# A change to a kernel

A Trainium2 kernel in Tile for eight cores. Each change is traced through the code before it is run; then its result is given, and at the end why.

## The inputs

From the reference program:

~~~python
kernel_name = 'mk_adj_preln_d2_adj_r2_e06740'
~~~

The reference program's inputs, by name, type and shape, before any split over the cores:

~~~text
x: bfloat16 [16, 512, 256]
adj: bfloat16 [16, 512, 512]
nodemask: bfloat16 [16, 512]
L0_gnn_Wq_w: bfloat16 [256, 256]
L0_gnn_Wq_b: bfloat16 [256]
L0_gnn_Wk_w: bfloat16 [256, 256]
L0_gnn_Wk_b: bfloat16 [256]
L0_gnn_Wv_w: bfloat16 [256, 256]
L0_gnn_Wv_b: bfloat16 [256]
L1_gnn_Wqk: bfloat16 [256, 512]
L1_gnn_Wv: bfloat16 [256, 256]
~~~

## The kernel

This version passes the check below.

~~~python
import concourse.bass as bass
from concourse import mybir
from concourse.libnrt import (
    PhysicalAddress,
    get_dma_mask_from_physical,
    logical_to_physical_core_id,
)
from concourse.masks import make_identity
BF = mybir.dt.bfloat16
F32 = mybir.dt.float32
ACT = mybir.ActivationFunctionType
ALU = mybir.AluOpType
AX = mybir.AxisListType
ENG = mybir.EngineType
NB = 2
N = 512
D = 256
T = 4
P = 128
CH = [2, 4]
def input_shard_spec():
    ax = ("core_a", "core_b", "hbm")
    return {
        "x": (ax, None, None),
        "adj": (ax, None, None),
        "nodemask": (ax, None),
    }
def kernel(tc, ins, outs):
    nc = tc.nc
    out = outs[0]
    with (
        tc.sbuf_pool(name="const", bufs=1) as cp,
        tc.sbuf_pool(name="big", bufs=1) as bp,
        tc.sbuf_pool(name="work", bufs=2) as wp,
        tc.psum_pool(name="ptr", bufs=2) as ptr,
        tc.psum_pool(name="pmm", bufs=3) as pmm,
        tc.psum_pool(name="pv", bufs=1) as pv,
        tc.psum_pool(name="psm", bufs=1) as psm,
    ):
        nc.scalar.preload_act_table_set("natural_log_exp_and_others")
        xs, adjs = [], []
        for b in range(NB):
            xs.append(bp.tile([P, T, D], BF, name=f"x{b}"))
            adjs.append(bp.tile([P, T, N], BF, name=f"adj{b}"))
        wq = cp.tile([P, 2, D], BF, name="wq")
        wk = cp.tile([P, 2, D], BF, name="wk")
        wv = cp.tile([P, 2, D], BF, name="wv")
        wqk1 = cp.tile([P, 2, 2 * D], BF, name="wqk1")
        g1 = cp.tile([P, 2, D], BF, name="g1")
        wv1 = cp.tile([P, 2, D], BF, name="wv1")
        bq = cp.tile([P, 2], BF, name="bq")
        bvb = cp.tile([P, D], BF, name="bvb")
        mask = cp.tile([P, NB, T], BF, name="mask")
        def load_x(b):
            nc.sync.dma_start(out=xs[b][:], in_=ins["x"][b].rearrange("(p t) d -> p t d", t=T))
        def load_adj(b):
            nc.sync.dma_start(out=adjs[b][:], in_=ins["adj"][b].rearrange("(p t) j -> p t j", t=T))
        load_x(0)
        nc.sync.dma_start(out=wq[:], in_=ins["L0_gnn_Wq_w"][:, :].rearrange("(b p) d -> p b d", p=P))
        nc.sync.dma_start(out=wk[:], in_=ins["L0_gnn_Wk_w"][:, :].rearrange("(b p) d -> p b d", p=P))
        nc.sync.dma_start(out=bq[:], in_=ins["L0_gnn_Wq_b"][:].rearrange("(b p) -> p b", p=P))
        nc.sync.dma_start(out=wv[:], in_=ins["L0_gnn_Wv_w"][:, :].rearrange("(b p) d -> p b d", p=P))
        nc.sync.dma_start(out=wqk1[:], in_=ins["L1_gnn_Wqk"][:, :].rearrange("(p b) o -> p b o", b=2))
        load_adj(0)
        load_x(1)
        load_adj(1)
        nc.sync.dma_start(out=wv1[:], in_=ins["L1_gnn_Wv"][:, :].rearrange("(p b) o -> p b o", b=2))
        ident = cp.tile([P, P], F32, name="ident")
        make_identity(nc, ident[:])
        identb = cp.tile([P, P], BF, name="identb")
        make_identity(nc, identb[:])
        nc.gpsimd.dma_start(out=bvb[:], in_=ins["L0_gnn_Wv_b"][:].unsqueeze(0).to_broadcast([P, D]))
        nc.gpsimd.dma_start(out=mask[:], in_=ins["nodemask"][:, :].rearrange("b (p t) -> p b t", t=T))
        eps = cp.tile([P, 1], F32, name="eps")
        nc.vector.memset(eps[:], 1e-5)
        ones = cp.tile([P, P], F32, name="ones")
        nc.gpsimd.memset(ones[:], 1.0)
        vs = [cp.tile([P, T, D + 2], BF, name=f"vs{b}") for b in range(NB)]
        for b in range(NB):
            nc.gpsimd.memset(vs[b][:, :, D:], 1.0)
        maskf = cp.tile([P, NB, T], F32, name="maskf")
        nc.gpsimd.tensor_copy(maskf[:], mask[:])
        mscale = cp.tile([P, NB, T], F32, name="mscale")
        nc.gpsimd.tensor_scalar(mscale[:], mask[:], 1.0 / 16.0, 0.0, ALU.mult, ALU.add)
        mine = [[bp.tile([P, T // CH[b], D], BF, name=f"mine{b}{c}") for c in range(CH[b])] for b in range(NB)]
        recv = [[bp.tile([P, 7, T // CH[b], D], BF, name=f"recv{b}{c}") for c in range(CH[b])] for b in range(NB)]
        def mine_t(b, t):
            k = T // CH[b]
            return mine[b][t // k][:, t % k, :]
        G = cp.tile([P, 2, 2, P], BF, name="G")
        u = cp.tile([P, 2], F32, name="u")
        wvT = cp.tile([P, 2, D], BF, name="wvT")
        wT = cp.tile([P, 2, 2, P, 2], BF, name="wT")
        def warm(n):
            pw = psm.tile([P, P], F32, tag="sm", name="pwarm")
            for _ in range(n):
                nc.tensor.matmul(pw[:], identb[:], identb[:])
        def prep0():
            pg = pmm.tile([P, 2, D], F32, tag="mm", name="pg")
            for a in range(2):
                for o in range(2):
                    nc.tensor.matmul(pg[:, a, :], wq[:, o, a::2], wk[:, o, :], start=o == 0, stop=o == 1)
            nc.scalar.copy(G[:], pg[:].rearrange("p a (k b) -> p a b k", b=2))
            pu = psm.tile([P, 2], F32, tag="sm", name="pu")
            for a in range(2):
                for o in range(2):
                    nc.tensor.matmul(pu[:, a:a + 1], wk[:, o, a::2], bq[:, o:o + 1], start=o == 0, stop=o == 1)
            nc.scalar.copy(u[:], pu[:])
        def prepv():
            pw = ptr.tile([P, 2, P], F32, tag="tr", name="pw")
            for o in range(2):
                nc.tensor.transpose(pw[:, o, :], wv[:, o, :].bitcast(F32), ident[:])
            nc.scalar.copy(wvT[:], pw[:].rearrange("p o k -> p (o k)").bitcast(BF).rearrange("p (k a) -> p a k", a=2))
        def prep1a():
            pt = ptr.tile([P, 2, 2, P], F32, tag="tr", name="pt")
            for qk in range(2):
                for e in range(2):
                    nc.tensor.transpose(pt[:, qk, e, :], wqk1[:, e, qk * D:(qk + 1) * D].bitcast(F32), ident[:])
            nc.scalar.copy(wT[:].rearrange("p q e k a -> p (q e k a)"), pt[:].rearrange("p q e k -> p (q e k)").bitcast(BF))
        def prep1b():
            pg = pmm.tile([P, 2, D], F32, tag="mm", name="pg1")
            for a in range(2):
                for o in range(2):
                    nc.tensor.matmul(pg[:, a, :], wT[:, 0, a, :, o], wT[:, 1, :, :, o].rearrange("p e k -> p k e"), start=o == 0, stop=o == 1)
            nc.scalar.copy(g1[:], pg[:])
        def tiles(shape, dt, name):
            return [bp.tile(shape, dt, name=f"{name}{b}") for b in range(NB)]
        hna = tiles([P, T, D], BF, "hna")
        hTa = tiles([P, N, 2], BF, "hTa")
        xb = tiles([P, T, D], F32, "xb")
        yT = tiles([P, 2, N], BF, "yT")
        aT = tiles([P, 2, N, 2], BF, "aT")
        pr = tiles([P, 2, N, 2], BF, "pr")
        x1 = tiles([P, T, D], F32, "x1")
        hnb = tiles([P, T, D], BF, "hnb")
        hTb = tiles([P, N, 2], BF, "hTb")
        hm = tiles([P, T, D], BF, "hm")
        qs = tiles([P, T, D], F32, "qs")
        wl = tiles([P, T], F32, "wl")
        mv = [[bp.tile([P, T, 2], F32, name=f"mv{k}{b}") for b in range(NB)] for k in range(2)]
        rs = [[bp.tile([P, T], F32, name=f"rs{k}{b}") for b in range(NB)] for k in range(2)]
        def stat(k, b, src, t):
            st = wp.tile([P, 6], F32, name="st", bufs=4)
            nc.vector.bn_stats(st[:], src[:, t, :])
            nc.vector.bn_aggr(mv[k][b][:, t, :], st[:])
        def rstd(k, b, t0, t1):
            nc.scalar.activation(rs[k][b][:, t0:t1], mv[k][b][:, t0:t1, 1], ACT.Ln, bias=eps[:])
            nc.scalar.activation(rs[k][b][:, t0:t1], rs[k][b][:, t0:t1], ACT.Exp, scale=-0.5)
        def norm(k, b, src, dst, t, eng):
            eng.tensor_scalar(dst[:, t, :], src[:, t, :], mv[k][b][:, t, 0:1], rs[k][b][:, t:t + 1], ALU.subtract, ALU.mult)
        def transpose_relu(hn, hT, split):
            for half in range(2):
                if half == 0 or split:
                    ph = ptr.tile([P, N], F32, tag="tr", name="ph")
                for t in (2 * half, 2 * half + 1):
                    nc.tensor.transpose(ph[:, t * P:(t + 1) * P], hn[:, t, :].bitcast(F32), ident[:])
                if split:
                    cols = slice(half * N // 2, (half + 1) * N // 2)
                    dst = hT[:, cols, :].rearrange("p n a -> p (n a)")
                    if half == 0:
                        nc.scalar.activation(dst, ph[:, cols].bitcast(BF), ACT.Relu)
                    else:
                        nc.vector.tensor_scalar(dst, ph[:, cols].bitcast(BF), 0.0, 0.0, ALU.max, ALU.add)
            if not split:
                nc.scalar.activation(hT[:].rearrange("p n a -> p (n a)"), ph[:].bitcast(BF), ACT.Relu)
        def add_bias(b):
            nc.gpsimd.tensor_tensor(xb[b][:], xs[b][:], bvb[:].unsqueeze(1).to_broadcast([P, T, D]), ALU.add)
        def adj_t(b, s):
            pa = ptr.tile([P, N], F32, tag="tr", name="pa")
            for t in range(T):
                nc.tensor.transpose(pa[:, t * P:(t + 1) * P], adjs[b][:, t, :].bitcast(F32)[:, s::2], ident[:])
            nc.vector.tensor_copy(aT[b][:, s].rearrange("p n a -> p (n a)"), pa[:].bitcast(BF))
        def proj_y(b):
            for bb in range(2):
                py = pmm.tile([P, N], F32, tag="mm", name="py")
                for a in range(2):
                    nc.tensor.matmul(py[:], G[:, a, bb, :], hTa[b][:, :, a], start=a == 0, stop=a == 1)
                nc.scalar.activation(yT[b][:, bb, :], py[:], ACT.Identity, bias=u[:, bb:bb + 1])
        def proj_v(b):
            for half in range(2):
                pvv = pmm.tile([P, 2, D], F32, tag="mm", name="pvv")
                for k in range(2):
                    t = half * 2 + k
                    for a in range(2):
                        nc.tensor.matmul(pvv[:, k, :], hTa[b][:, t * P:(t + 1) * P, a], wvT[:, a, :], start=a == 0, stop=a == 1)
                nc.scalar.copy(vs[b][:, half * 2:half * 2 + 2, :D], pvv[:])
        def score(b, s):
            ex = wp.tile([P, N, 2], BF, name="ex")
            for c in range(2):
                tk = 2 * s + c
                ps = pmm.tile([P, N], F32, tag="mm", name="ps")
                for a in range(2):
                    nc.tensor.matmul(ps[:], hTa[b][:, tk * P:(tk + 1) * P, a], yT[b][:, a, :], start=a == 0, stop=a == 1)
                nc.scalar.activation(ex[:, :, c], ps[:], ACT.Exp)
            nc.vector.tensor_tensor(pr[b][:, s], ex[:], aT[b][:, s], ALU.mult)
        def attend(b, t):
            po = pmm.tile([P, D + 2], F32, tag="mm", name="po")
            for tk in range(T):
                nc.tensor.matmul(po[:, :D + 1], pr[b][:, tk // 2, t * P:(t + 1) * P, tk % 2], vs[b][:, tk, :D + 1], start=tk == 0, stop=tk == T - 1)
            rd = wp.tile([P, 1], F32, name="rd")
            nc.vector.reciprocal(rd[:], po[:, D:D + 1])
            nc.vector.scalar_tensor_tensor(x1[b][:, t, :], po[:, :D], rd[:], xb[b][:, t, :], ALU.mult, ALU.add)
            stat(1, b, x1[b], t)
        def masked(b, t):
            nc.gpsimd.tensor_scalar(hm[b][:, t, :], hnb[b][:, t, :], 0.0, maskf[:, b, t:t + 1], ALU.max, ALU.mult)
        def proj_q(b, half):
            pq = pmm.tile([P, 2, D], F32, tag="mm", name="pq")
            for k in range(2):
                t = half * 2 + k
                for a in range(2):
                    nc.tensor.matmul(pq[:, k, :], hTb[b][:, t * P:(t + 1) * P, a], g1[:, a, :], start=a == 0, stop=a == 1)
            nc.scalar.copy(qs[b][:, half * 2:half * 2 + 2, :], pq[:])
        def agg(b, t):
            pa = pmm.tile([P, D], F32, tag="mm", name="pagg")
            for tj in range(T):
                nc.tensor.matmul(pa[:], aT[b][:, tj // 2, t * P:(t + 1) * P, tj % 2], hm[b][:, tj, :], start=tj == 0, stop=tj == T - 1)
            junk = wp.tile([P, D], BF, name="junk")
            nc.vector.scalar_tensor_tensor(junk[:], qs[b][:, t, :], mscale[:, b, t:t + 1], pa[:], ALU.mult, ALU.mult, accum_out=wl[b][:, t:t + 1])
        def proj_v2(b):
            v2 = pv.tile([P, T, D], F32, name="v2")
            for t in range(T):
                for a in range(2):
                    nc.tensor.matmul(v2[:, t, :], hTb[b][:, t * P:(t + 1) * P, a], wv1[:, a, :], start=a == 0, stop=a == 1)
            return v2
        def node_softmax(b):
            w = wl[b]
            mx = wp.tile([P, 1], BF, name="mx")
            nc.vector.tensor_reduce(mx[:], w[:], AX.X, ALU.max)
            pm = psm.tile([P, P], F32, tag="sm", name="pm")
            nc.tensor.matmul(pm[:], mx[:].to_broadcast([P, P]), identb[:])
            gm = wp.tile([P, 1], F32, name="gm")
            nc.vector.tensor_reduce(gm[:], pm[:], AX.X, ALU.max, negate=True)
            es = wp.tile([P, T], F32, name="es")
            sm = wp.tile([P, 1], F32, name="sm1")
            nc.scalar.activation(es[:], w[:], ACT.Exp, bias=gm[:], accum_out=sm[:])
            pt = psm.tile([P, 1], F32, tag="sm", name="ptot")
            nc.tensor.matmul(pt[:], ones[:], sm[:])
            ri = wp.tile([P, 1], F32, name="ri")
            nc.vector.reciprocal(ri[:], pt[:])
            nc.vector.tensor_scalar(es[:], es[:], ri[:], 0.0, ALU.mult, ALU.add)
            return es
        def final(b, v2, es, order):
            for t, who in order:
                if who == "v":
                    nc.vector.scalar_tensor_tensor(mine_t(b, t), v2[:, t, :], es[:, t:t + 1], x1[b][:, t, :], ALU.mult, ALU.add)
                else:
                    tmp = wp.tile([P, D], F32, name="tmp")
                    nc.scalar.mul(tmp[:], v2[:, t, :], es[:, t:t + 1])
                    nc.gpsimd.tensor_tensor(mine_t(b, t), tmp[:], x1[b][:, t, :], ALU.add)
        def ship(cc, sems, b):
            k = T // CH[b]
            for arm in tc.SwitchCoreId([ENG.Pool, ENG.SP], n=256):
                rank = arm.logical % 8
                base = arm.logical - rank
                zero = logical_to_physical_core_id(base, arm.node_id_4)
                if rank:
                    pa = PhysicalAddress.from_phys(zero, node_id=arm.node_id_4)
                    for c in range(CH[b]):
                        cc.remote_dma(
                            recv[b][c][:, rank - 1], mine[b][c][:], remote_sem=sems[c], pid=pa.pnc, routing_id=pa.rid,
                            dma_engine_mask=get_dma_mask_from_physical(arm.pa.phys, zero),
                        )
                else:
                    total = 0
                    for r in range(1, 8):
                        src = logical_to_physical_core_id(base + r, arm.node_id_4)
                        total += bin(get_dma_mask_from_physical(src, zero)).count("1")
                    cc.wait_entry_barrier(synchronizes=[recv[b][c][:] for c in range(CH[b])])
                    dst = out[:, :, :].rearrange("(r b) (p t) d -> b p r t d", b=NB, t=T)[b]
                    for c in range(CH[b]):
                        nc.sync.dma_start(out=dst[:, 0, c * k:(c + 1) * k], in_=mine[b][c][:])
                    for c in range(CH[b]):
                        cc.wait_inc(sems[c], total, acquire=[recv[b][c][:]])
                        nc.sync.dma_start(out=dst[:, 1:, c * k:(c + 1) * k], in_=recv[b][c][:])
        with tc.collective(
            replica_groups=[list(range(8))],
            shared_outs=[recv[b][c][:] for b in range(NB) for c in range(CH[b])],
            sems=sum(CH),
        ) as cc, tc.manual_schedule(engines={ENG.PE, ENG.Activation, ENG.DVE, ENG.Pool}):
            warm(20)
            for t in range(T):
                stat(0, 0, xs[0], t)
                if t == 1:
                    rstd(0, 0, 0, 2)
            rstd(0, 0, 2, 4)
            prep0()
            prepv()
            for t in range(T):
                norm(0, 0, xs[0], hna[0], t, nc.vector)
            prep1a()
            transpose_relu(hna[0], hTa[0], True)
            add_bias(0)
            proj_y(0)
            for t in range(T):
                stat(0, 1, xs[1], t)
            adj_t(0, 0)
            rstd(0, 1, 0, 4)
            prep1b()
            proj_v(0)
            adj_t(0, 1)
            for t in range(T):
                norm(0, 1, xs[1], hna[1], t, nc.vector)
            score(0, 0)
            score(0, 1)
            transpose_relu(hna[1], hTa[1], False)
            add_bias(1)
            adj_t(1, 0)
            adj_t(1, 1)
            attend(0, 0)
            attend(0, 1)
            proj_y(1)
            rstd(1, 0, 0, 2)
            attend(0, 2)
            attend(0, 3)
            for t in (0, 1):
                norm(1, 0, x1[0], hnb[0], t, nc.vector)
            rstd(1, 0, 2, 4)
            proj_v(1)
            for t in (2, 3):
                norm(1, 0, x1[0], hnb[0], t, nc.vector)
            for t in range(T):
                masked(0, t)
            score(1, 0)
            transpose_relu(hnb[0], hTb[0], False)
            score(1, 1)
            proj_q(0, 0)
            attend(1, 0)
            attend(1, 1)
            proj_q(0, 1)
            rstd(1, 1, 0, 2)
            attend(1, 2)
            attend(1, 3)
            agg(0, 0)
            for t in (0, 1):
                norm(1, 1, x1[1], hnb[1], t, nc.vector)
            agg(0, 1)
            rstd(1, 1, 2, 4)
            for t in (2, 3):
                norm(1, 1, x1[1], hnb[1], t, nc.vector)
            agg(0, 2)
            agg(0, 3)
            for t in range(T):
                masked(1, t)
            transpose_relu(hnb[1], hTb[1], True)
            v20 = proj_v2(0)
            es0 = node_softmax(0)
            proj_q(1, 0)
            proj_q(1, 1)
            final(0, v20, es0, [(0, "v"), (1, "v"), (3, "a"), (2, "v")])
            agg(1, 0)
            agg(1, 1)
            ship(cc, cc.sems[:CH[0]], 0)
            agg(1, 2)
            agg(1, 3)
            v21 = proj_v2(1)
            es1 = node_softmax(1)
            final(1, v21, es1, [(3, "a"), (0, "v"), (1, "v"), (2, "v")])
            ship(cc, cc.sems[CH[0]:], 1)
~~~

## The check

Each version is built for the chip and then run in the instruction-level simulator with its race detector on. The run must end, and the outputs must be finite and agree with the reference within bounds. A version can fail by a data race, a semaphore race, a deadlock, NaN or inf, wrong values, a read of memory that it has not written, or a refusal by the build. The simulator fills memory that was never written with NaN and refuses most reads of bytes that still belong to an earlier tile. Tile gives a tile its slot at its first write; tiles of one tag take their slots in the order in which the code first writes them, while other ready work may be reordered; a deadlock over slots is found when the kernel is built.

## Change 1, to the kernel above

~~~diff
--- before.py
+++ after.py
@@ -55,29 +55,39 @@
             nc.sync.dma_start(out=xs[b][:], in_=ins["x"][b].rearrange("(p t) d -> p t d", t=T))
         def load_adj(b):
             nc.sync.dma_start(out=adjs[b][:], in_=ins["adj"][b].rearrange("(p t) j -> p t j", t=T))
-        load_x(0)
+        ones = cp.tile([P, N], BF, name="ones")
+        nc.vector.memset(ones[:], 1.0)
+        for hf in range(2):
+            nc.sync.dma_start(out=xs[0][:, 2 * hf:2 * hf + 2], in_=ins["x"][0].rearrange("(p t) d -> p t d", t=T)[:, 2 * hf:2 * hf + 2])
         nc.sync.dma_start(out=wq[:], in_=ins["L0_gnn_Wq_w"][:, :].rearrange("(b p) d -> p b d", p=P))
         nc.sync.dma_start(out=wk[:], in_=ins["L0_gnn_Wk_w"][:, :].rearrange("(b p) d -> p b d", p=P))
-        nc.sync.dma_start(out=bq[:], in_=ins["L0_gnn_Wq_b"][:].rearrange("(b p) -> p b", p=P))
         nc.sync.dma_start(out=wv[:], in_=ins["L0_gnn_Wv_w"][:, :].rearrange("(b p) d -> p b d", p=P))
-        nc.sync.dma_start(out=wqk1[:], in_=ins["L1_gnn_Wqk"][:, :].rearrange("(p b) o -> p b o", b=2))
         load_adj(0)
         load_x(1)
+        nc.sync.dma_start(out=wqk1[:], in_=ins["L1_gnn_Wqk"][:, :].rearrange("(p b) o -> p b o", b=2))
         load_adj(1)
         nc.sync.dma_start(out=wv1[:], in_=ins["L1_gnn_Wv"][:, :].rearrange("(p b) o -> p b o", b=2))
         ident = cp.tile([P, P], F32, name="ident")
         make_identity(nc, ident[:])
         identb = cp.tile([P, P], BF, name="identb")
         make_identity(nc, identb[:])
+        nc.gpsimd.dma_start(out=bq[:], in_=ins["L0_gnn_Wq_b"][:].rearrange("(b p) -> p b", p=P))
         nc.gpsimd.dma_start(out=bvb[:], in_=ins["L0_gnn_Wv_b"][:].unsqueeze(0).to_broadcast([P, D]))
         nc.gpsimd.dma_start(out=mask[:], in_=ins["nodemask"][:, :].rearrange("b (p t) -> p b t", t=T))
         eps = cp.tile([P, 1], F32, name="eps")
         nc.vector.memset(eps[:], 1e-5)
-        ones = cp.tile([P, P], F32, name="ones")
-        nc.gpsimd.memset(ones[:], 1.0)
+        onesf = cp.tile([P, P], F32, name="onesf")
+        nc.gpsimd.memset(onesf[:], 1.0)
+        cmat = cp.tile([P, 2, D], BF, name="cmat")
+        nc.gpsimd.memset(cmat[:], -1.0 / D)
+        for o in range(2):
+            blk = cmat[:, o, o * P:(o + 1) * P]
+            nc.gpsimd.affine_select(out=blk, in_=blk, compare_op=ALU.not_equal, fill=1.0 - 1.0 / D, base=0, pattern=[[-1, P]], channel_multiplier=1)
+        mcol = cp.tile([P, 1], BF, name="mcol")
+        nc.gpsimd.memset(mcol[:], 1.0 / D)
         vs = [cp.tile([P, T, D + 2], BF, name=f"vs{b}") for b in range(NB)]
         for b in range(NB):
-            nc.gpsimd.memset(vs[b][:, :, D:], 1.0)
+            nc.gpsimd.memset(vs[b][:, :, D:D + 1], 1.0)
         maskf = cp.tile([P, NB, T], F32, name="maskf")
         nc.gpsimd.tensor_copy(maskf[:], mask[:])
         mscale = cp.tile([P, NB, T], F32, name="mscale")
@@ -89,28 +99,34 @@
             return mine[b][t // k][:, t % k, :]
         G = cp.tile([P, 2, 2, P], BF, name="G")
         u = cp.tile([P, 2], F32, name="u")
-        wvT = cp.tile([P, 2, D], BF, name="wvT")
+        wvT = cp.tile([P, 2, D + 2], BF, name="wvT")
         wT = cp.tile([P, 2, 2, P, 2], BF, name="wT")
-        def warm(n):
-            pw = psm.tile([P, P], F32, tag="sm", name="pwarm")
+        def warm(n, cols=N):
+            pw = psm.tile([P, cols], F32, tag="sm", name="pwarm")
             for _ in range(n):
-                nc.tensor.matmul(pw[:], identb[:], identb[:])
+                nc.tensor.matmul(pw[:], ones[:, :P], ones[:, :cols])
         def prep0():
             pg = pmm.tile([P, 2, D], F32, tag="mm", name="pg")
             for a in range(2):
                 for o in range(2):
                     nc.tensor.matmul(pg[:, a, :], wq[:, o, a::2], wk[:, o, :], start=o == 0, stop=o == 1)
-            nc.scalar.copy(G[:], pg[:].rearrange("p a (k b) -> p a b k", b=2))
             pu = psm.tile([P, 2], F32, tag="sm", name="pu")
             for a in range(2):
                 for o in range(2):
                     nc.tensor.matmul(pu[:, a:a + 1], wk[:, o, a::2], bq[:, o:o + 1], start=o == 0, stop=o == 1)
+            nc.scalar.copy(G[:], pg[:].rearrange("p a (k b) -> p a b k", b=2))
             nc.scalar.copy(u[:], pu[:])
         def prepv():
-            pw = ptr.tile([P, 2, P], F32, tag="tr", name="pw")
-            for o in range(2):
-                nc.tensor.transpose(pw[:, o, :], wv[:, o, :].bitcast(F32), ident[:])
-            nc.scalar.copy(wvT[:], pw[:].rearrange("p o k -> p (o k)").bitcast(BF).rearrange("p (k a) -> p a k", a=2))
+            pw = pmm.tile([P, 2, D], F32, tag="mm", name="pw")
+            for a in range(2):
+                for o in range(2):
+                    nc.tensor.matmul(pw[:, a, :], wv[:, o, a::2], cmat[:, o, :], start=o == 0, stop=o == 1)
+            pm = psm.tile([P, 2], F32, tag="sm", name="pwm")
+            for a in range(2):
+                for o in range(2):
+                    nc.tensor.matmul(pm[:, a:a + 1], wv[:, o, a::2], mcol[:], start=o == 0, stop=o == 1)
+            nc.scalar.copy(wvT[:, :, :D], pw[:])
+            nc.scalar.copy(wvT[:, :, D], pm[:])
         def prep1a():
             pt = ptr.tile([P, 2, 2, P], F32, tag="tr", name="pt")
             for qk in range(2):
@@ -132,22 +148,33 @@
         aT = tiles([P, 2, N, 2], BF, "aT")
         pr = tiles([P, 2, N, 2], BF, "pr")
         x1 = tiles([P, T, D], F32, "x1")
-        hnb = tiles([P, T, D], BF, "hnb")
+        x1c = tiles([P, T, D], BF, "x1c")
         hTb = tiles([P, N, 2], BF, "hTb")
         hm = tiles([P, T, D], BF, "hm")
         qs = tiles([P, T, D], F32, "qs")
         wl = tiles([P, T], F32, "wl")
-        mv = [[bp.tile([P, T, 2], F32, name=f"mv{k}{b}") for b in range(NB)] for k in range(2)]
+        mv = tiles([P, T, 2], F32, "mv")
         rs = [[bp.tile([P, T], F32, name=f"rs{k}{b}") for b in range(NB)] for k in range(2)]
-        def stat(k, b, src, t):
-            st = wp.tile([P, 6], F32, name="st", bufs=4)
-            nc.vector.bn_stats(st[:], src[:, t, :])
-            nc.vector.bn_aggr(mv[k][b][:, t, :], st[:])
-        def rstd(k, b, t0, t1):
-            nc.scalar.activation(rs[k][b][:, t0:t1], mv[k][b][:, t0:t1, 1], ACT.Ln, bias=eps[:])
-            nc.scalar.activation(rs[k][b][:, t0:t1], rs[k][b][:, t0:t1], ACT.Exp, scale=-0.5)
-        def norm(k, b, src, dst, t, eng):
-            eng.tensor_scalar(dst[:, t, :], src[:, t, :], mv[k][b][:, t, 0:1], rs[k][b][:, t:t + 1], ALU.subtract, ALU.mult)
+        ssq = tiles([P, T], F32, "ssq")
+        mxb = tiles([P, T], F32, "mxb")
+        mx1 = tiles([P, T], F32, "mx1")
+        mr = tiles([P, T], F32, "mr")
+        msr = tiles([P, T], F32, "msr")
+        mb = cp.tile([P, 2], F32, name="mb")
+        bvc = cp.tile([P, D], F32, name="bvc")
+        def stats(b, ts):
+            sts = []
+            for t in ts:
+                st = wp.tile([P, 6], F32, name="st", bufs=8)
+                nc.vector.bn_stats(st[:], xs[b][:, t, :])
+                sts.append(st)
+            for t, st in zip(ts, sts):
+                nc.vector.bn_aggr(mv[b][:, t, :], st[:])
+        def rstd(b, t0, t1):
+            nc.scalar.activation(rs[0][b][:, t0:t1], mv[b][:, t0:t1, 1], ACT.Ln, bias=eps[:])
+            nc.scalar.activation(rs[0][b][:, t0:t1], rs[0][b][:, t0:t1], ACT.Exp, scale=-0.5)
+        def norm(b, t):
+            nc.vector.tensor_scalar(hna[b][:, t, :], xs[b][:, t, :], mv[b][:, t, 0:1], rs[0][b][:, t:t + 1], ALU.subtract, ALU.mult)
         def transpose_relu(hn, hT, split):
             for half in range(2):
                 if half == 0 or split:
@@ -163,8 +190,18 @@
                         nc.vector.tensor_scalar(dst, ph[:, cols].bitcast(BF), 0.0, 0.0, ALU.max, ALU.add)
             if not split:
                 nc.scalar.activation(hT[:].rearrange("p n a -> p (n a)"), ph[:].bitcast(BF), ACT.Relu)
+        def center_bias():
+            st = wp.tile([P, 6], F32, name="st", bufs=8)
+            nc.vector.bn_stats(st[:], bvb[:])
+            nc.vector.bn_aggr(mb[:], st[:])
+            nc.vector.tensor_scalar(bvc[:], bvb[:], mb[:, 0:1], 0.0, ALU.subtract, ALU.add)
         def add_bias(b):
-            nc.gpsimd.tensor_tensor(xb[b][:], xs[b][:], bvb[:].unsqueeze(1).to_broadcast([P, T, D]), ALU.add)
+            neg = wp.tile([P, T], F32, name="neg")
+            nc.gpsimd.tensor_scalar(neg[:], mv[b][:, :, 0], -1.0, 0.0, ALU.mult, ALU.add)
+            for t in range(T):
+                nc.gpsimd.tensor_scalar(xb[b][:, t, :], xs[b][:, t, :], neg[:, t:t + 1], 1.0, ALU.add, ALU.mult)
+            nc.gpsimd.tensor_tensor(xb[b][:], xb[b][:], bvc[:].unsqueeze(1).to_broadcast([P, T, D]), ALU.add)
+            nc.gpsimd.tensor_scalar(mxb[b][:], mv[b][:, :, 0], mb[:, 0:1], 1.0, ALU.add, ALU.mult)
         def adj_t(b, s):
             pa = ptr.tile([P, N], F32, tag="tr", name="pa")
             for t in range(T):
@@ -182,8 +219,13 @@
                 for k in range(2):
                     t = half * 2 + k
                     for a in range(2):
-                        nc.tensor.matmul(pvv[:, k, :], hTa[b][:, t * P:(t + 1) * P, a], wvT[:, a, :], start=a == 0, stop=a == 1)
+                        nc.tensor.matmul(pvv[:, k, :], hTa[b][:, t * P:(t + 1) * P, a], wvT[:, a, :D], start=a == 0, stop=a == 1)
                 nc.scalar.copy(vs[b][:, half * 2:half * 2 + 2, :D], pvv[:])
+            pvm = psm.tile([P, T], F32, tag="sm", name="pvm")
+            for t in range(T):
+                for a in range(2):
+                    nc.tensor.matmul(pvm[:, t:t + 1], hTa[b][:, t * P:(t + 1) * P, a], wvT[:, a, D:D + 1], start=a == 0, stop=a == 1)
+            nc.scalar.copy(vs[b][:, :, D + 1], pvm[:])
         def score(b, s):
             ex = wp.tile([P, N, 2], BF, name="ex")
             for c in range(2):
@@ -196,13 +238,25 @@
         def attend(b, t):
             po = pmm.tile([P, D + 2], F32, tag="mm", name="po")
             for tk in range(T):
-                nc.tensor.matmul(po[:, :D + 1], pr[b][:, tk // 2, t * P:(t + 1) * P, tk % 2], vs[b][:, tk, :D + 1], start=tk == 0, stop=tk == T - 1)
+                nc.tensor.matmul(po[:], pr[b][:, tk // 2, t * P:(t + 1) * P, tk % 2], vs[b][:, tk, :], start=tk == 0, stop=tk == T - 1)
+            return po
+        def residual(b, t, po):
             rd = wp.tile([P, 1], F32, name="rd")
             nc.vector.reciprocal(rd[:], po[:, D:D + 1])
-            nc.vector.scalar_tensor_tensor(x1[b][:, t, :], po[:, :D], rd[:], xb[b][:, t, :], ALU.mult, ALU.add)
-            stat(1, b, x1[b], t)
+            nc.vector.scalar_tensor_tensor(x1c[b][:, t, :], po[:, :D], rd[:], xb[b][:, t, :], ALU.mult, ALU.add)
+            nc.vector.scalar_tensor_tensor(mx1[b][:, t:t + 1], po[:, D + 1:D + 2], rd[:], mxb[b][:, t:t + 1], ALU.mult, ALU.add)
+            nc.gpsimd.tensor_scalar(x1[b][:, t, :], x1c[b][:, t, :], mx1[b][:, t:t + 1], 1.0, ALU.add, ALU.mult)
+        def square(b, t):
+            sq = wp.tile([P, D], BF, name="sq")
+            nc.scalar.activation(sq[:], x1c[b][:, t, :], ACT.Square, accum_out=ssq[b][:, t:t + 1])
+        def scales(b):
+            r = rs[1][b]
+            nc.scalar.activation(r[:], ssq[b][:], ACT.Ln, bias=eps[:], scale=1.0 / D)
+            nc.scalar.activation(r[:], r[:], ACT.Exp, scale=-0.5)
+            nc.vector.tensor_tensor(mr[b][:], r[:], maskf[:, b, :], ALU.mult)
+            nc.gpsimd.tensor_tensor(msr[b][:], r[:], mscale[:, b, :], ALU.mult)
         def masked(b, t):
-            nc.gpsimd.tensor_scalar(hm[b][:, t, :], hnb[b][:, t, :], 0.0, maskf[:, b, t:t + 1], ALU.max, ALU.mult)
+            nc.vector.tensor_scalar(hm[b][:, t, :], x1c[b][:, t, :], 0.0, mr[b][:, t:t + 1], ALU.max, ALU.mult)
         def proj_q(b, half):
             pq = pmm.tile([P, 2, D], F32, tag="mm", name="pq")
             for k in range(2):
@@ -214,38 +268,47 @@
             pa = pmm.tile([P, D], F32, tag="mm", name="pagg")
             for tj in range(T):
                 nc.tensor.matmul(pa[:], aT[b][:, tj // 2, t * P:(t + 1) * P, tj % 2], hm[b][:, tj, :], start=tj == 0, stop=tj == T - 1)
+            return pa
+        def weigh(b, t, pa):
             junk = wp.tile([P, D], BF, name="junk")
-            nc.vector.scalar_tensor_tensor(junk[:], qs[b][:, t, :], mscale[:, b, t:t + 1], pa[:], ALU.mult, ALU.mult, accum_out=wl[b][:, t:t + 1])
+            nc.vector.scalar_tensor_tensor(junk[:], qs[b][:, t, :], msr[b][:, t:t + 1], pa[:], ALU.mult, ALU.mult, accum_out=wl[b][:, t:t + 1])
         def proj_v2(b):
-            v2 = pv.tile([P, T, D], F32, name="v2")
-            for t in range(T):
-                for a in range(2):
-                    nc.tensor.matmul(v2[:, t, :], hTb[b][:, t * P:(t + 1) * P, a], wv1[:, a, :], start=a == 0, stop=a == 1)
+            v2 = []
+            for half in range(2):
+                pvh = pv.tile([P, 2, D], F32, name=f"v2{half}")
+                for k in range(2):
+                    t = 2 * half + k
+                    for a in range(2):
+                        nc.tensor.matmul(pvh[:, k, :], hTb[b][:, t * P:(t + 1) * P, a], wv1[:, a, :], start=a == 0, stop=a == 1)
+                v2 += [pvh[:, 0, :], pvh[:, 1, :]]
             return v2
-        def node_softmax(b):
-            w = wl[b]
+        def soft0(b):
             mx = wp.tile([P, 1], BF, name="mx")
-            nc.vector.tensor_reduce(mx[:], w[:], AX.X, ALU.max)
+            nc.vector.tensor_reduce(mx[:], wl[b][:], AX.X, ALU.max)
             pm = psm.tile([P, P], F32, tag="sm", name="pm")
             nc.tensor.matmul(pm[:], mx[:].to_broadcast([P, P]), identb[:])
+            return pm
+        def soft1(b, pm):
             gm = wp.tile([P, 1], F32, name="gm")
             nc.vector.tensor_reduce(gm[:], pm[:], AX.X, ALU.max, negate=True)
             es = wp.tile([P, T], F32, name="es")
             sm = wp.tile([P, 1], F32, name="sm1")
-            nc.scalar.activation(es[:], w[:], ACT.Exp, bias=gm[:], accum_out=sm[:])
+            nc.scalar.activation(es[:], wl[b][:], ACT.Exp, bias=gm[:], accum_out=sm[:])
             pt = psm.tile([P, 1], F32, tag="sm", name="ptot")
-            nc.tensor.matmul(pt[:], ones[:], sm[:])
+            nc.tensor.matmul(pt[:], onesf[:], sm[:])
+            nc.vector.tensor_tensor(es[:], es[:], rs[1][b][:], ALU.mult)
+            return es, pt
+        def soft2(es, pt):
             ri = wp.tile([P, 1], F32, name="ri")
             nc.vector.reciprocal(ri[:], pt[:])
             nc.vector.tensor_scalar(es[:], es[:], ri[:], 0.0, ALU.mult, ALU.add)
-            return es
         def final(b, v2, es, order):
             for t, who in order:
                 if who == "v":
-                    nc.vector.scalar_tensor_tensor(mine_t(b, t), v2[:, t, :], es[:, t:t + 1], x1[b][:, t, :], ALU.mult, ALU.add)
+                    nc.vector.scalar_tensor_tensor(mine_t(b, t), v2[t], es[:, t:t + 1], x1[b][:, t, :], ALU.mult, ALU.add)
                 else:
                     tmp = wp.tile([P, D], F32, name="tmp")
-                    nc.scalar.mul(tmp[:], v2[:, t, :], es[:, t:t + 1])
+                    nc.scalar.mul(tmp[:], v2[t], es[:, t:t + 1])
                     nc.gpsimd.tensor_tensor(mine_t(b, t), tmp[:], x1[b][:, t, :], ALU.add)
         def ship(cc, sems, b):
             k = T // CH[b]
@@ -277,82 +340,79 @@
             shared_outs=[recv[b][c][:] for b in range(NB) for c in range(CH[b])],
             sems=sum(CH),
         ) as cc, tc.manual_schedule(engines={ENG.PE, ENG.Activation, ENG.DVE, ENG.Pool}):
-            warm(20)
-            for t in range(T):
-                stat(0, 0, xs[0], t)
-                if t == 1:
-                    rstd(0, 0, 0, 2)
-            rstd(0, 0, 2, 4)
+            warm(9)
+            stats(0, (0, 1))
+            rstd(0, 0, 2)
             prep0()
             prepv()
-            for t in range(T):
-                norm(0, 0, xs[0], hna[0], t, nc.vector)
+            stats(0, (2, 3))
+            norm(0, 0)
+            norm(0, 1)
+            rstd(0, 2, 4)
+            norm(0, 2)
+            norm(0, 3)
+            transpose_relu(hna[0], hTa[0], True)
+            adj_t(0, 0)
+            proj_y(0)
+            center_bias()
+            adj_t(0, 1)
+            stats(1, range(T))
+            add_bias(0)
+            proj_v(0)
+            rstd(1, 0, 4)
             prep1a()
-            transpose_relu(hna[0], hTa[0], True)
-            add_bias(0)
-            proj_y(0)
-            for t in range(T):
-                stat(0, 1, xs[1], t)
-            adj_t(0, 0)
-            rstd(0, 1, 0, 4)
+            score(0, 0)
+            for t in range(T):
+                norm(1, t)
+            score(0, 1)
+            add_bias(1)
+            transpose_relu(hna[1], hTa[1], False)
+            adj_t(1, 0)
             prep1b()
-            proj_v(0)
-            adj_t(0, 1)
-            for t in range(T):
-                norm(0, 1, xs[1], hna[1], t, nc.vector)
-            score(0, 0)
-            score(0, 1)
-            transpose_relu(hna[1], hTa[1], False)
-            add_bias(1)
-            adj_t(1, 0)
+            for t in range(T):
+                po = attend(0, t)
+                residual(0, t, po)
             adj_t(1, 1)
-            attend(0, 0)
-            attend(0, 1)
             proj_y(1)
-            rstd(1, 0, 0, 2)
-            attend(0, 2)
-            attend(0, 3)
-            for t in (0, 1):
-                norm(1, 0, x1[0], hnb[0], t, nc.vector)
-            rstd(1, 0, 2, 4)
             proj_v(1)
-            for t in (2, 3):
-                norm(1, 0, x1[0], hnb[0], t, nc.vector)
+            for t in range(T):
+                square(0, t)
+            transpose_relu(x1c[0], hTb[0], False)
+            scales(0)
+            score(1, 0)
             for t in range(T):
                 masked(0, t)
-            score(1, 0)
-            transpose_relu(hnb[0], hTb[0], False)
             score(1, 1)
-            proj_q(0, 0)
-            attend(1, 0)
-            attend(1, 1)
-            proj_q(0, 1)
-            rstd(1, 1, 0, 2)
-            attend(1, 2)
-            attend(1, 3)
-            agg(0, 0)
-            for t in (0, 1):
-                norm(1, 1, x1[1], hnb[1], t, nc.vector)
-            agg(0, 1)
-            rstd(1, 1, 2, 4)
-            for t in (2, 3):
-                norm(1, 1, x1[1], hnb[1], t, nc.vector)
-            agg(0, 2)
-            agg(0, 3)
+            for half in range(2):
+                proj_q(0, half)
+            for t in range(T):
+                pa = agg(0, t)
+                weigh(0, t, pa)
+            for t in range(T):
+                po = attend(1, t)
+                residual(1, t, po)
+                square(1, t)
+            pm = soft0(0)
+            v20 = proj_v2(0)
+            transpose_relu(x1c[1], hTb[1], True)
+            scales(1)
+            es0, pt0 = soft1(0, pm)
             for t in range(T):
                 masked(1, t)
-            transpose_relu(hnb[1], hTb[1], True)
-            v20 = proj_v2(0)
-            es0 = node_softmax(0)
-            proj_q(1, 0)
-            proj_q(1, 1)
+            for half in range(2):
+                proj_q(1, half)
+            soft2(es0, pt0)
             final(0, v20, es0, [(0, "v"), (1, "v"), (3, "a"), (2, "v")])
-            agg(1, 0)
-            agg(1, 1)
+            for t in range(2):
+                pa = agg(1, t)
+                weigh(1, t, pa)
             ship(cc, cc.sems[:CH[0]], 0)
-            agg(1, 2)
-            agg(1, 3)
+            for t in range(2, T):
+                pa = agg(1, t)
+                weigh(1, t, pa)
             v21 = proj_v2(1)
-            es1 = node_softmax(1)
-            final(1, v21, es1, [(3, "a"), (0, "v"), (1, "v"), (2, "v")])
+            pm = soft0(1)
+            es1, pt1 = soft1(1, pm)
+            soft2(es1, pt1)
+            final(1, v21, es1, [(0, "v"), (3, "a"), (1, "v"), (2, "v")])
             ship(cc, cc.sems[CH[0]:], 1)
~~~

### Trace

1. Hunks in order.
   - Loads: `ones` becomes [P, N] BF, set on DVE. `xs[0]` arrives in two DMAs. `bq` moves to the gpsimd queue and `wqk1` moves later.
   - Constants: `onesf`, `cmat`, `mcol`; the `vs` memset shrinks to column D; `wvT` gets D+2 columns.
   - `warm` writes [P, 512]; `prep0` is reordered; `prepv` uses matmuls in tags "mm" and "sm".
   - `hnb` becomes `x1c`; new `ssq`, `mxb`, `mx1`, `mr`, `msr`, `mb`, `bvc`; `mv` is per batch; `st` has bufs=8.
   - `center_bias` is new and `add_bias` centres. `proj_v` adds `pvm`; `attend` splits off `residual`; `square` and `scales` are new.
   - `agg`/`weigh` split, `v2` becomes two tiles, softmax becomes three parts, and the schedule is rewritten.

2. Loads: do the two DMAs cover `xs[0]`? hf=0 writes t 0:2 and hf=1 writes t 2:4, with the same slice on the DRAM side. `stats(0, (0, 1))` reads the first half and `stats(0, (2, 3))` the second. `bq` is still loaded before `prep0` reads it, now as a SWDGE copy.

3. `cmat`: the memset fills -1/256 over [P, 2, 256]. For o=0 the select covers columns 0:128, for o=1 columns 128:256. The value is p - i, `not_equal` keeps the input, and the diagonal gets 255/256. Both constants are exact in bf16. So cmat[p,o,n] = delta(o*128+p, n) - 1/256, every element written.

4. `prepv`: does the new product keep the old layout? The old `wvT[k,a,n]` was Wv[n, 2k+a]. Now `pw[k,a,n]` sums `wv[p,o,2k+a]*cmat[p,o,n]`, which is Wv[n,2k+a] minus its mean over n. `pm[k,a]` is that mean. The copies write columns 0:D and D; column D+1 stays unwritten. The reads are `wvT[:, a, :D]` and `wvT[:, a, D:D+1]`, so the unwritten column is never touched.

5. Does the narrower `vs` memset leave NaN for `attend`, which now reads all 258 columns? Columns 0:256 come from the `pvv` copies (t 0:2, then 2:4), column 256 from the memset, and column 257 from `nc.scalar.copy(vs[b][:, :, D + 1], pvm[:])` for all four t. `proj_v(b)` precedes `attend(b, ...)` for both batches. `po` is 258 fp32 = 1032 bytes, inside a bank.

6. Accumulation bits: `pw` holds two groups in one bank, but group a=0 runs start and stop before a=1 starts. The PSUM page of the Trainium skill says a first matmul clears bits, not data, so the finished group survives. The `pwm` pairs and the four `pvm` pairs are likewise consecutive.

7. PSUM space: ptr 2, pmm 3, psm 1 (`pwarm` is 512*4 = 2048 bytes, exactly one bank). pv has "v20" and "v21" at 2*256*4 = 2048 bytes each, 2 banks. Total 8 of 8.

8. Tag "sm", one slot: pwarm, pu, pwm, pvm(0), pvm(1), pm, ptot, pm, ptot.
   - Can a reader sit behind a later writer? `pu` is copied by ACT after `G`; G needs only `pg`, so `pwm` can follow.
   - `pvm` is copied at once. `pm` of `soft0(0)` lives across `proj_v2(0)`, `transpose_relu` and `scales(1)`, none of which uses "sm".
   - The `gm` reduce then frees it for ptot, and `soft2`'s reciprocal frees ptot before `soft0(1)`. Between `soft1` and `soft2` only "mm" tiles are allocated.

9. Tag "mm", three slots: `attend(0, 0)` returns `po` and `residual` reads it before the next allocation in code; the middle trip t=2 and last t=3 do the same. `weigh` follows each `agg`. The `py`, `pvv`, `ps` and `pq` tiles have their ACT reader next. Tag "tr" is the same: each ph, pa or pt has its evacuation right after its PE writes. No engine order crosses a release.

10. `v20` and `v21`: batch 1 reuses both slots after `final(0, ...)` read t=0..3, in code before `proj_v2(1)`. In `final(0)` ACT reads t=3 and DVE t=2 in the bank of `v21`. Could they collide? Both are accesses to one tile's bank, and the bank tracker serialises different engines there.

11. "st": the largest burst is `stats(1, range(T))`, four tiles in a tag of eight, each read by `bn_aggr` in the same call. `neg`, `rd`, `sq`, `es` have two slots and at most two live users.

12. LayerNorm algebra. `xb` = x - mean(x) + bvc, and bvc = bvb - mean(bvb). Adding po/den with centred V gives `x1c`. `mx1` = po[:, 257]*rd + mean(x) + mean(b), and `x1` = x1c + mx1. Softmax row weights sum to one after `rd`, so the mean is right. Each `scalar_tensor_tensor` has one PSUM tensor input, within the VectorE limit.

13. Scaling: `ssq` sums squares in fp32 from t=0 to t=3, and `scales` runs after all four squares in both batches. r = exp(-0.5 ln(ssq/256 + 1e-5)). Relu commutes with positive r, so hm gets r*mask through `mr`, q gets r/16*mask through `msr`, and V2 gets r through `es*rs[1][b]`. That multiply comes after the Exp wrote its sum, so the denominator excludes r. All three uses of the normalised value carry r exactly once.

14. Precision: `x1c` is bf16 and `x1` is rebuilt from it. That adds one bf16 rounding to a residual whose final form `mine` is bf16 anyway. The centred part is smaller than or comparable to x, so the loss is of output size. The unscaled transposes carry bf16 pairs as fp32, as a plain move.

15. Legality: the Pool operations touch `mv`, `xs`, `xb`, `x1c`, `mx1` and `rs`, all SBUF; none takes `po` or `pvm`. The scalar operands are fp32 [P,1]. `ACT.Square` may or may not be in the preloaded set; the ScalarE page says a load is placed before each activation needing one, which costs time only.

16. Readers before writers: `bvc` and `mb` come from `center_bias` ahead of `add_bias(0)`; `mv[1]` from `stats(1)` ahead of `add_bias(1)`. `wT` is filled by `prep1a` before `prep1b`, and `g1` before `proj_q`. `aT[1]` is complete before `score(1, 0)`, while `mr` precedes `masked`. `onesf` feeds ptot and `ones` feeds the warm matmuls.

17. SBUF growth is a few KiB, with the large tiles near 108 KiB per partition, far under the limit. `ship` and its semaphores are untouched, and both calls still follow their `final`.

18. Weighing: no step found a fault. The riskiest new access is `attend`'s read of `vs` column 257, closed by the `pvm` copy in `proj_v`. The remaining exposure is the bf16 `x1c` rounding against the bounds. The forecast is a pass.

Verdict before the run: it passes the check (chance of passing: 87 in 100).

### Result

The version passed the check.

## Why change 1 passed

A near version was refused by the build:

~~~text
ValueError: I-337: Engine Pool is invalid for TensorScalarPtr instruction. Must be DVE. A scalar_tensor_tensor runs only on the Vector engine (DVE), and the compiler refuses the program. Use nc.vector.scalar_tensor_tensor
~~~

From that version to this one:

~~~diff
--- before.py
+++ after.py
@@ -197,6 +197,9 @@
             nc.vector.tensor_scalar(bvc[:], bvb[:], mb[:, 0:1], 0.0, ALU.subtract, ALU.add)
         def add_bias(b):
-            for t in range(T):
-                nc.gpsimd.scalar_tensor_tensor(xb[b][:, t, :], xs[b][:, t, :], mv[b][:, t, 0:1], bvc[:], ALU.subtract, ALU.add)
+            neg = wp.tile([P, T], F32, name="neg")
+            nc.gpsimd.tensor_scalar(neg[:], mv[b][:, :, 0], -1.0, 0.0, ALU.mult, ALU.add)
+            for t in range(T):
+                nc.gpsimd.tensor_scalar(xb[b][:, t, :], xs[b][:, t, :], neg[:, t:t + 1], 1.0, ALU.add, ALU.mult)
+            nc.gpsimd.tensor_tensor(xb[b][:], xb[b][:], bvc[:].unsqueeze(1).to_broadcast([P, T, D]), ALU.add)
             nc.gpsimd.tensor_scalar(mxb[b][:], mv[b][:, :, 0], mb[:, 0:1], 1.0, ALU.add, ALU.mult)
         def adj_t(b, s):
@@ -297,5 +300,7 @@
             return es, pt
         def soft2(es, pt):
-            nc.vector.tensor_scalar(es[:], es[:], pt[:], 0.0, ALU.divide, ALU.add)
+            ri = wp.tile([P, 1], F32, name="ri")
+            nc.vector.reciprocal(ri[:], pt[:])
+            nc.vector.tensor_scalar(es[:], es[:], ri[:], 0.0, ALU.mult, ALU.add)
         def final(b, v2, es, order):
             for t, who in order:
~~~

The place where the build could most easily have refused is the new Pool work on the centred residual. The subtraction of the mean plus the centred bias is naturally one fused `scalar_tensor_tensor` with a per-partition scalar, and the near version wrote it that way: `nc.gpsimd.scalar_tensor_tensor(xb[b][:, t, :], xs[b][:, t, :], mv[b][:, t, 0:1], bvc[:], ...)`. The message states the deciding rule: that instruction runs only on DVE.

The passing version splits it. `neg` is made by a Pool `tensor_scalar`, each `xb[b][:, t, :]` by another, and `bvc` is added by a Pool `tensor_tensor`. Every remaining `scalar_tensor_tensor` (in `residual`, `weigh` and `final`) is on `nc.vector`, and the instructions left on Pool touch SBUF only.

The near version also differs in `soft2`, where `ALU.divide` by `pt` became `reciprocal` and a multiply. The message does not name that line, so whether the division would have been accepted is not run.

The other exposure is `attend`, which now reads all of `vs[b][:, tk, :]` although the memset covers only column D. `nc.scalar.copy(vs[b][:, :, D + 1], pvm[:])` in `proj_v` fills column 257 before `attend` for both batches. The mean therefore travels with the weights, and `mx1` restores it.

On a chip. No chip run of this version is shown, and a pass in the simulator leaves that open.

The trace in hindsight. The forecast was right. Steps 5, 12 and 13 carry it: column 257 is written, the mean is restored, and the row scale enters once per use. Step 15 checked that the Pool operands lie in SBUF but not which instructions Pool may run; the near version shows that this was the nearer risk.

Step 10 holds: `proj_v2` names its tiles `v20` and `v21` by half, not by batch, so t=2 and t=3 of batch 0 are both in the tile named `v21`; the Python variables `v20` and `v21` in the schedule are the lists of the two batches.

The pass settles step 18's doubt about the rounding of `x1c` within the check's bounds. Step 17's "near 108 KiB" was given without a sum. Step 15 left open whether `ACT.Square` is in the preloaded set.

To carry over. When arithmetic is put on Pool, check that the instruction itself is allowed there, not only that its operands are in SBUF: by the build message, `scalar_tensor_tensor` runs only on the Vector engine. When a memset shrinks while a matmul's read widens, find the writer of each uncovered column.
